# A change to a kernel

A Trainium2 kernel in raw Bass for eight cores. Each change is traced through the code before it is run; then its result is given, and at the end why.

## The inputs

From the reference program:

~~~python
kernel_name = 'mk_recurrent_d1_jaxref_1024_f14e6c'
~~~

The reference program's inputs, by name, type and shape, before any split over the cores:

~~~text
L0_attn_x: float32 [4, 4096, 1024]
L0_attn_Wq: float32 [1024, 1024]
L0_attn_bq: float32 [1024]
L0_attn_Wk: float32 [1024, 1024]
L0_attn_bk: float32 [1024]
L0_attn_Wv: float32 [1024, 1024]
L0_attn_bv: float32 [1024]
L0_attn_Wo: float32 [1024, 1024]
L0_attn_norm_w: float32 [64]
L0_ffn_gate_w: float32 [8, 1024]
L0_ffn_gate_b: float32 [8]
L0_ffn_expert_w: float32 [8, 1024, 1024]
L0_ffn_expert_b: float32 [8, 1024]
~~~

## The kernel

This version passes the check below. Parts that the changes do not touch are left out, as marked.

~~~python
import numpy as np
import ml_dtypes
import concourse.bass as bass
import concourse.mybir as mybir
from concourse.bass_utils import run_bass_kernel_spmd
from contextlib import ExitStack
F32 = mybir.dt.float32
BF16 = mybir.dt.bfloat16
U32 = mybir.dt.uint32
AF = mybir.ActivationFunctionType
ALU = mybir.AluOpType
AX = mybir.AxisListType
# ... lines 13 to 18 left out
def make_cfg(S=4096, D=1024, NH=16, NE=8):
# ... lines 20 to 29 left out
def build_program(cfg):
    nc = bass.Bass("TRN2", target_bir_lowering=False)
    S, D, KI, C2, RC = cfg["S"], cfg["D"], cfg["KI"], cfg["C2"], cfg["RC"]
    SO, RCO, NE, NQG = cfg["SO"], cfg["RCO"], cfg["NE"], cfg["NQG"]
    NG = S // 512
    NGO = SO // 512
    NTILE = (2 * SO + 127 * NE) // 128
# ... lines 37 to 44 left out
    gb_d = dt("gb", [128, NE], F32, kind="ExternalInput")
# ... lines 46 to 48 left out
    bv_d = dt("bv_bc", [128, D], F32, kind="ExternalInput")
# ... lines 50 to 53 left out
    mk_d = dt("masks_h", [2, 128, 128], BF16, kind="ExternalInput")
    rm_d = dt("rmat", [2, 128, 128], BF16, kind="ExternalInput")
    rt_d = dt("rtab", [128, 128], F32, kind="ExternalInput")
    ti_d = dt("tokid", [128, 4 * RCO], U32, kind="ExternalInput")
    s0_d = dt("slots0", [NTILE * 128, 2], U32, kind="ExternalInput")
    qsp_d = dt("qsp", [C2, 128, SO], BF16)
    ksp_d = dt("ksp", [C2, 128, S], BF16)
    vsp_d = dt("vsp", [C2, 128, S], BF16)
# ... lines 62 to 64 left out
    slot_d = dt("slots", [NTILE * 128, 2], U32)
    y_d = [dt(f"ysum{i}", [SO + 128, 512], F32) for i in range(2)]
    out_d = dt("out", [SO, D], F32, kind="ExternalOutput")
    tiles = []
    for g in range(NG):
        tiles += [(g, "K", q) for q in range(4)]
        if g < NGO:
            tiles += [(g, "Q", q) for q in range(4)]
        tiles += [(g, "V", r) for r in range(4)]
    NT = len(tiles)
    n_kq = np.cumsum([t[1] != "V" for t in tiles])
    n_q = np.cumsum([t[1] == "Q" for t in tiles])
    n_v = np.cumsum([t[1] == "V" for t in tiles])
    NKQ = int(n_kq[-1])
    last_q = max(n for n in range(NT) if tiles[n][1] == "Q")
    last_k = max(n for n in range(NT) if tiles[n][1] == "K")
# ... lines 81 to 83 left out
        for qg in range(NQG):
# ... lines 85 to 156 left out
    sem = lambda name: es.enter_context(nc.semaphore(name))
    with es:
# ... lines 159 to 162 left out
        sb2 = sbt("sb2", 33824, BF16)
        ident = sbt("ident", 128, BF16)
        ones4 = sbt("ones4", 4, BF16)
        masks = sbt("masks", 2 * 128, BF16)
        rmat = sbt("rmat", 2 * 128, BF16)
        rtab = sbt("rtab", 128, F32)
        tokid = sbt("tokid", 4 * RCO, U32)
        st_rs = sbt("st_rs", RC, F32)
        st_nb = sbt("st_nb", RC, F32)
        bqT = sbt("bqT", C2, F32)
        bkT = sbt("bkT", C2, F32)
        gb_bc = sbt("gb_bc", NE, F32)
        nw4 = sbt("nw4", 4, F32)
        bst = sbt("bst", 2 * 2 * 6, F32)
        mv = sbt("mv", 2 * 4 * 2, F32)
        lnv = sbt("lnv", 4, F32)
        vk = sbt("vk", 64, F32)
        rk2 = [sbt(f"rk2_{i}", 64, F32) for i in range(2)]
        gw_sb = sbt("gw_sb", KI * NE, BF16)
# ... lines 182 to 188 left out
        cst = sbt("cst", 4, F32)
        mkp = sbt("mkp", 2 * RCO * NE - NE, BF16)
        def f32(t, a, n):
            return t[:, a:a + 2 * n].bitcast(F32)
        wk, wv, wq = we[0:2], we[2:4], we[4:6]
        xnT = [we[6][:, :], we[7][:, :]]
        xbuf = [f32(we[8 + i // 2], 2048 * (i % 2), 1024) for i in range(8)]
        rope = [f32(we[12 + i], 0, 2048) for i in range(2)]
        tb = [f32(we[14 + i], 0, 2048) for i in range(2)]
# ... lines 198 to 205 stand in the diff
        RE = RCO * NE
        L, W, O1, O2, PRE, POS = (
            f32(sb2, 23552 + 2 * RE * i, RE) for i in range(6))
        XE = f32(sb2, 25088, NTILE * NE)
        TE = f32(sb2, 25712, NE * 16)
        TB = f32(sb2, 25968, NE * NE)
        MK = mkp[:, RE - NE:2 * RE - NE]
        M1, M2, R1, R2, DD, EX, DN, P1, P2 = (
            f32(sb2, 26224 + 2 * RCO * i, RCO) for i in range(9))
        CNT, TL, TS, TEND = (f32(sb2, 26512 + 16 * i, NE) for i in range(4))
# ... lines 216 to 222 stand in the diff
        xs = [sb2[:, 27680 + 1024 * i:28704 + 1024 * i] for i in range(2)]
        xsT = [sb2[:, 29728 + 1024 * i:30752 + 1024 * i] for i in range(2)]
        yst = [f32(sb2, 31776 + 1024 * i, 512) for i in range(2)]
        zero = f32(sb2, 27680, 1024)
        woT = sb2[:, 0:8192]
        xnr = [f32(sb2, 18432 + 2048 * i, 1024) for i in range(2)]
# ... lines 229 to 233 left out
        def pst(name, cols, dtp):
            return es.enter_context(nc.psum_tensor(name, [128, cols], dtp))
        p01, p23, p45 = (pst(n, 1024, F32) for n in ("p01", "p23", "p45"))
        p6 = pst("p6", 512, F32)
        pbt = pst("pbt", 1024, BF16)
        ptri = [p01, p23, p45]
        pz = p6
        pmo = pbt[:, :].bitcast(F32)
        s_id, s_const, s_bv, s_small, s_set, s_mk, s_rc = (
            sem(n) for n in ("ident", "const", "ld_bv", "small", "cst_set",
                             "ld_masks", "ld_routing"))
        s_wk = [sem(f"ld_wk{i}") for i in range(4)]
        s_wq = [sem(f"ld_wq{i}") for i in range(4)]
        s_wv = [sem(f"ld_wv{i}") for i in range(2)]
# ... lines 248 to 256 stand in the diff
        s_pj, s_sq, s_var, s_rot, s_add = (
            sem(n) for n in ("proj", "sq", "var", "rot", "added"))
        s_vk, s_rk = sem("vk"), sem("rk2")
        s_lq, s_rq = sem("rq_log"), sem("rq2")
        s_vb, s_vm = sem("v_biased"), sem("v_scaled")
        s_kst = [sem(f"kq_stored{i}") for i in range(4)]
        s_vout = [sem(f"v_stored{i}") for i in range(3)]
        s_rqo = [sem(f"rq_stored{i}") for i in range(2)]
        s_lg, s_le, s_rt, s_ge, s_rm = (
            sem(n) for n in ("logits", "logits_out", "routed", "gate_exp",
                             "prefix"))
        s_zf, s_sca, s_sid = sem("slots_set"), sem("slots"), sem("ld_slots")
# ... lines 269 to 274 stand in the diff
            sem(n) for n in ("scores", "act_sq", "dve_cp", "dve_sq",
                             "pool_sq", "masked", "av"))
        s_zc = sem("z_copied")
        s_zout = [sem(f"z_stored{i}") for i in range(2)]
        s_xg = [sem(f"ld_xs{i}") for i in range(2)]
        s_mt, s_mh, s_me = sem("xs_turned"), sem("half_tile"), sem("chunk_out")
        s_yo = [sem(f"y_stored{i}") for i in range(2)]
        s_yg = [sem(f"ld_y{i}") for i in range(4)]
        s_xc = [sem(f"ld_xc{i}") for i in range(4)]
        s_zr = sem("ld_z")
        s_eb, s_o = sem("bias_mm"), sem("o_mm")
        s_t2, s_sil, s_xr, s_s, s_pr = (
            sem(n) for n in ("gated_y", "silu", "xn_row", "s_row",
                             "gated"))
        s_fin = [sem(f"final{i}") for i in range(2)]
        s_out = [sem(f"out{i}") for i in range(4)]
# ... lines 291 to 296 left out
        def load_x(E, rc):
            if rc >= 8:
                E.wait_ge(s_xn, rc - 7)
# ... lines 300 to 302 left out
        def load_rope(E, g):
            if g >= 2:
                E.wait_ge(s_rot, 4 * int(n_kq[last_tile(g - 2)]))
            E.dma_start(
                out=rope[g % 2].rearrange("p (j r) -> p j r", j=4),
                in_=rope_d[:, :, g * 512:(g + 1) * 512].rearrange(
                    "j p r -> p j r")).then_inc(s_rope[g % 2], 16)
        def store_xn(E, rc):
# ... lines 311 to 316 stand in the diff
                E.wait_ge(s_av, first_step[(w - 1, 0)])
            E.dma_start(out=kTw[sl], in_=ksp_d[w, :, :]
                        ).then_inc(s_kv[sl], 16)
            E.dma_start(out=v_w[sl], in_=vsp_d[w, :, :]
                        ).then_inc(s_kv[sl], 16)
        def wait_projections(E):
            E.wait_ge(s_var, NKQ)
            E.wait_ge(s_gt, 2)
            E.wait_ge(s_rt, RT_END)
            for i in range(4):
                E.wait_ge(s_kst[i], 16 * (NKQ // 4))
                E.wait_ge(s_xno[i], 16 * RCO // 4)
            for i in range(3):
                E.wait_ge(s_vout[i], 16 * ((RC // 2 + 2 - i) // 3))
            for i in range(2):
                E.wait_ge(s_rqo[i], 16 * (2 * NGO))
        def load_q(E, n):
            w, qg = divmod(n, NQG)
            if n >= 4:
                E.wait_ge(s_sc, first_step[divmod(n - 3, NQG)])
            E.dma_start(out=qT[n % 4],
                        in_=qsp_d[w, :, qg * 512:(qg + 1) * 512]
                        ).then_inc(s_qT[n % 4], 16)
        def load_rqb(E, n):
            w, qg = divmod(n, NQG)
            if n >= 2:
                E.wait_ge(s_zc, n - 1)
            for u in range(2):
                E.dma_start(
                    out=rqb[n % 2][64 * u:64 * u + 64, :],
                    in_=rq2_d[2 * w + u:2 * w + u + 1,
                              qg * 512:(qg + 1) * 512]
                    .broadcast_to([64, 512])).then_inc(s_rqb[n % 2], 16)
        def store_z(E, n):
            w, qg = divmod(n, NQG)
            E.wait_ge(s_zc, n + 1)
            E.dma_start(out=zsp_d[w, :, qg * 512:(qg + 1) * 512],
# ... lines 354 to 369 left out
        def sync_program(E):
# ... lines 371 to 373 left out
                load_x(E, rc)
            E.dma_start(out=ones4[:, :], in_=o4_d[:, :]).then_inc(s_const, 16)
            E.dma_start(out=bqT[:, :], in_=bqT_d[:, :]).then_inc(s_const, 16)
# ... lines 377 to 402 stand in the diff
                    load_x(E, 4 * g + 8 + q)
                if kind != "V":
                    m = int(n_kq[n]) - 1
                    E.wait_ge(s_add, 2 * m + 2)
                    to = ksp_d if kind == "K" else qsp_d
# ... lines 408 to 411 left out
                    ).then_inc(s_kst[m % 4], 16)
                if kind == "Q":
# ... lines 414 to 418 left out
                if kind == "V":
                    rc = 4 * g + q
                    if q % 2 == 1:
                        j = rc // 2
                        E.wait_ge(s_vm, 2 * rc + 2)
                        E.dma_start(
                            out=vsp_d[:, :, j * 256:(j + 1) * 256].rearrange(
# ... lines 426 to 435 stand in the diff
                            out=sidx[:, :].rearrange("p (k o) -> p k o", o=2),
# ... lines 437 to 445 stand in the diff
                if b - 1 in start_of and start_of[b - 1] >= 1:
                    n = start_of[b - 1]
                    if n + 3 < NQ:
                        load_q(E, n + 3)
                if b - 3 in start_of and 1 <= start_of[b - 3] < NQ - 1:
                    load_rqb(E, start_of[b - 3] + 1)
# ... lines 452 to 465 left out
            for rc in range(RCO):
                E.wait_ge(s_fin[rc % 2], rc // 2 + 1)
                E.dma_start(out=out_d[rc * 128:(rc + 1) * 128, :],
                            in_=yo[rc % 4]).then_inc(s_out[rc % 4], 16)
                if rc + 4 < RCO:
# ... lines 471 to 482 stand in the diff
        def pe_slot_free(E, n):
            if n >= 3:
                if tiles[n - 3][1] == "V":
# ... lines 486 to 488 left out
                    E.wait_ge(s_rot, 4 * int(n_kq[n - 3]))
        def pe_kq(E, n):
# ... lines 491 to 497 stand in the diff
                for ki in range(KI):
                    mm = E.matmul(
                        ptri[n % 3][:, eo * 512:(eo + 1) * 512],
                        w[c // 4][:, c % 4 * D + ki * 128:
                                  c % 4 * D + ki * 128 + 128],
                        xnT[g % 2][:, ki * 512:(ki + 1) * 512],
                        start=(ki == 0), stop=(ki == KI - 1))
                mm.then_inc(s_pj, 1)
        def pe_var(E, n):
            g, kind, q = tiles[n]
            m = int(n_kq[n]) - 1
            if m == 0:
# ... lines 510 to 515 stand in the diff
                    if g == NGO + 1:
                        E.wait_ge(s_rt, RT_PRE)
                for b in range(4):
                    for eo in range(2):
                        mm = E.matmul(
                            p6[:, b * 16 + 4 * q:b * 16 + 4 * q + 4],
# ... lines 522 to 524 left out
            else:
# ... lines 526 to 530 left out
                for eo in range(2):
                    mm = E.matmul(p6[0:4, :], ones4[:, :],
                                  sqb[m % 3][:, eo * 512:(eo + 1) * 512],
                                  start=(eo == 0), stop=(eo == 1))
            mm.then_inc(s_var, 1)
        def pe_v(E, n):
# ... lines 537 to 540 left out
            for half in range(2):
                for ki in range(KI):
                    mm = E.matmul(
                        ptri[n % 3][:, half * 512:(half + 1) * 512],
                        xnT[g % 2][:, ki * 512 + r * 128:
                                   ki * 512 + r * 128 + 128],
                        wv[half][:, ki * 512:(ki + 1) * 512],
                        start=(ki == 0), stop=(ki == KI - 1))
                mm.then_inc(s_pj, 1)
        def pe_logits(E, g, r):
# ... lines 551 to 554 left out
            for ki in range(KI):
                mm = E.matmul(
                    p6[:, r * NE:(r + 1) * NE],
                    xnT[g % 2][:, ki * 512 + r * 128:
                               ki * 512 + r * 128 + 128],
                    gw_sb[:, ki * NE:(ki + 1) * NE],
                    start=(ki == 0), stop=(ki == KI - 1))
            if r == 3:
                mm.then_inc(s_lg, 1)
        def pe_prefix(E):
            E.wait_ge(s_vk, NGO + 1)
            E.wait_ge(s_rc, 48)
            E.wait_ge(s_rt, RT_MK)
            RE = RCO * NE
            E.matmul(p6[:, 128:128 + RE], rmat[:, 0:128], MK,
                     start=True, stop=False)
            for d in range(1, RCO):
                E.matmul(p6[:, 128:128 + RE], rmat[:, 128:256],
                         mkp[:, RE - NE - NE * d:2 * RE - NE - NE * d],
                         start=False, stop=(d == RCO - 1))
            for rc in range(RCO):
                mm = E.matmul(p6[:, 256:256 + NE], rmat[:, 128:256],
                              MK[:, rc * NE:(rc + 1) * NE],
                              start=(rc == 0), stop=(rc == RCO - 1))
# ... lines 579 to 585 stand in the diff
            for j in range(8):
                rc = 8 * h + j
                mm = E.transpose(pbt[0:NE, j * 128:(j + 1) * 128],
                                 gd[:, rc * NE:(rc + 1) * NE], ident[:, :])
            mm.then_inc(s_gT, 1)
        def pe_scores(E, i):
            w, qg, kn, kb, off, mask, who = steps[i]
# ... lines 593 to 600 stand in the diff
                else:
                    E.wait_ge(s_cpy, int(n_cpy[i - 3]))
            for u in range(2):
                mm = E.matmul(
                    ptri[i % 3][:, u * 512 + off:(u + 1) * 512],
                    kTw[w % 2][64 * u:64 * u + 64, kb * 128:(kb + 1) * 128],
                    qT[n % 4][64 * u:64 * u + 64, off:512],
                    start=True, stop=True, tile_position=(64 * u, 0))
            mm.then_inc(s_sc, 1)
        def pe_av(E, i):
            w, qg, kn, kb, off, mask, who = steps[i]
            n = w * NQG + qg
            if mask is not None:
                E.wait_ge(s_mask, int(n_mask[i]))
            elif who == "A":
                E.wait_ge(s_act, int(n_act[i]))
            elif who == "V":
                E.wait_ge(s_own, int(n_own_sq[i]))
            else:
# ... lines 620 to 625 stand in the diff
                    v_w[w % 2][:, kb * 128 + u * 64:kb * 128 + u * 64 + 64],
                    pat[i % 6][:, u * 512 + off:(u + 1) * 512],
                    start=(kn == 0), stop=(kn == last_kn[qg]),
                    tile_position=(0, 64 * u), skip_group_check=True)
            mm.then_inc(s_av, 1)
        def pe_turn(E, c):
# ... lines 632 to 635 left out
            for ki in range(KI):
                mm = E.transpose(pbt[:, ki * 128:(ki + 1) * 128],
                                 xs[k % 2][:, ki * 128:(ki + 1) * 128],
                                 ident[:, :])
            mm.then_inc(s_mt, 1)
        def pe_half(E, c, te):
            kind, k, half = chunks[c]
            at = [E.to_reg(te * 2 + WE_BASE + 8192 * (half * KI + ki))
                  for ki in range(KI)]
            E.wait_ge(s_me, c)
            for ki in range(KI):
                mm = E.matmul(pmo, xsT[k % 2][:, ki * 128:(ki + 1) * 128],
                              we[half * KI + ki][:, bass.ds(te, 512)],
                              start=(ki == 0), stop=(ki == KI - 1))
                E.free_register(at[ki])
            mm.then_inc(s_mh, 1)
        def tensor_program(E):
# ... lines 653 to 661 left out
                if n >= 1 and tiles[n - 1][1] != "V":
                    pe_var(E, n - 1)
                if g + 1 < NG:
                    if n + 1 < NT and kind != "V" and tiles[n + 1][1] == "V":
# ... lines 666 to 673 left out
                if tiles[n] == (NGO, "V", 1):
                    pe_prefix(E)
                if tiles[n] == (NG - 1, "K", 1):
                    pe_gates(E, 0)
                if tiles[n] == (NG - 1, "V", 0):
                    pe_gates(E, 1)
            E.wait_ge(s_vb, 2 * RC)
            E.wait_ge(s_sq, 2 * NKQ)
            E.wait_ge(s_rot, 4 * NKQ)
            E.wait_ge(s_vk, NG)
# ... lines 684 to 693 left out
            for b in range(len(chunk_at)):
# ... lines 695 to 700 left out
                for c in chunk_at[b]:
# ... lines 702 to 706 left out
                    else:
                        if c == 1:
                            E.wait_ge(s_we, 16 * 2 * KI)
# ... lines 710 to 715 left out
            for rc in range(RCO):
                if rc >= 1:
                    E.wait_ge(s_t2, rc)
                for half in range(2):
                    mm = E.matmul(p45[:, half * 512:(half + 1) * 512],
# ... lines 721 to 723 left out
                mm.then_inc(s_eb, 1)
# ... lines 725 to 730 left out
                for half in range(2):
                    for hp in range(C2):
                        mm = E.matmul(
                            ptri[rc % 2][:, half * 512:(half + 1) * 512],
                            zall[hp][:, rc * 128:(rc + 1) * 128],
                            woT[:, hp * D + half * 512:
# ... lines 737 to 756 stand in the diff
                    E.wait_ge(s_xno[rc % 4], 16 * (rc // 4))
            E.activation(xnbf[rc % 4], xbuf[rc % 8], AF.Identity,
                         scale=st_rs[:, rc:rc + 1], bias=st_nb[:, rc:rc + 1]
                         ).then_inc(s_xn, 1)
        def act_xnT(E, rc):
            g, r = divmod(rc, 4)
            E.wait_ge(s_tr, rc + 1)
            if g >= 2 and r == 0:
                E.wait_ge(s_pj, 2 * last_tile(g - 2) + 2)
                if g - 2 < NGO:
                    E.wait_ge(s_lg, g - 1)
            E.copy(xnT[g % 2].rearrange("p (k n) -> p k n", k=KI)
                   [:, :, r * 128:(r + 1) * 128],
                   pbt[:, :].rearrange("p (k n) -> p k n", k=KI)
                   ).then_inc(s_xnT, 1)
        def act_rope(E, g):
            E.wait_ge(s_rope[g % 2], 16 * (g // 2 + 1))
            for j in range(4):
                R = rope[g % 2][:, 512 * j:512 * j + 512]
                E.activation(R, R, AF.Copy, scale=nw4[:, j:j + 1]
                             ).then_inc(s_nw, 1)
        def act_square(E, n):
            g, kind, q = tiles[n]
            m = int(n_kq[n]) - 1
            b = bqT if kind == "Q" else bkT
            if m >= 3:
                E.wait_ge(s_var, m - 2)
            for eo in range(2):
                E.wait_ge(s_pj, 2 * n + eo + 1)
                E.activation(sqb[m % 3][:, eo * 512:(eo + 1) * 512],
                             ptri[n % 3][:, eo * 512:(eo + 1) * 512],
                             AF.Square, bias=b[:, 2 * q + eo:2 * q + eo + 1]
                             ).then_inc(s_sq, 1)
        def act_rq(E, n):
            k = int(n_q[n]) - 1
            E.wait_ge(s_var, int(n_kq[n]))
            if k >= 2:
                E.wait_ge(s_rq, k - 1)
            E.activation(lnq[k % 2][0:4, :], p6[0:4, :], AF.Ln,
                         bias=cst[0:4, 1:2], scale=cst[0:4, 2:3]
# ... lines 797 to 800 left out
            E.activation(rq2[k % 2][0:4, :], lnq[k % 2][0:4, :], AF.Exp,
                         scale=-1.0).then_inc(s_rq, 1)
        def act_gates(E, h):
            E.wait_ge(s_gT, h + 1)
            E.copy(gt_sb[0:NE, h * 1024:(h + 1) * 1024], pbt[0:NE, :]
# ... lines 806 to 815 left out
        def act_chunk(E, c):
            kind, k, half = chunks[c]
            if kind == "T":
                E.wait_ge(s_mt, k + 1)
                E.copy(xsT[k % 2], pbt[:, :]).then_inc(s_me, 1)
            else:
                j = int(n_half[c]) - 1
                E.wait_ge(s_mh, j + 1)
                if k >= 1:
                    E.wait_ge(s_yo[half], 16 * k)
                E.activation(yst[half], pmo, AF.Copy, scale=gate_of(k)
# ... lines 827 to 851 stand in the diff
                            act_norm(E, 4 * g + 7)
                    if kind == "V":
                        act_xnT(E, 4 * g + 4 + q)
                    if kind == "V" and q == 3:
                        act_rope(E, g + 1)
                if tiles[n] == (1, "K", 0):
# ... lines 858 to 862 left out
                    E.dma_start(out=xn_d[SO:SO + 128, :],
                                in_=sb2[:, 27680:28704]).then_inc(s_az, 16)
                if g in (1, 2) and kind == "K" and q in (1, 3):
# ... lines 866 to 870 left out
                if tiles[n] == (NGO, "V", 0):
                    E.wait_ge(s_rt, RT_DD)
                    E.activation(EX, DD, AF.Exp).then_inc(s_ge, 1)
                if tiles[n] == (NG - 1, "K", 2):
# ... lines 875 to 883 stand in the diff
                    if w >= 1 and w + 1 < C2:
                        load_kv(E, w + 1)
                if b < NB:
# ... lines 887 to 892 left out
            for rc in range(RCO):
# ... lines 894 to 896 left out
                E.activation(xnr[rc % 2], xc[rc % 4], AF.Identity,
                             scale=st_rs[:, rc:rc + 1],
                             bias=st_nb[:, rc:rc + 1]).then_inc(s_xr, 1)
                E.wait_ge(s_t2, rc + 1)
                E.activation(y1[rc], y1[rc], AF.Silu).then_inc(s_sil, 1)
        def dve_stats(E, rc):
            g, r = divmod(rc, 4)
            B = bst[:, 12 * (rc % 2):12 * (rc % 2) + 12]
            E.wait_ge(s_x[rc % 8], 16 * (rc // 8 + 1))
            if rc >= 2:
                E.wait_ge(s_mv, rc - 1)
            for h in range(2):
                E.bn_stats(B[:, 6 * h:6 * h + 6],
                           xbuf[rc % 8][:, 512 * h:512 * h + 512]
# ... lines 911 to 927 stand in the diff
            b = bqT if kind == "Q" else bkT
            if m == 0:
                E.wait_ge(s_const, 16 * 4)
# ... lines 931 to 933 left out
            for j in range(4):
# ... lines 935 to 937 left out
                E.scalar_tensor_tensor(
# ... lines 939 to 942 left out
                    ALU.add, ALU.mult).then_inc(s_rot, 1)
        def dve_rk2(E, g):
            n = [i for i in range(NT) if tiles[i] == (g, "K", 3)][0]
            E.wait_ge(s_var, int(n_kq[n]))
            E.tensor_scalar(vk[:, :], p6[:, 0:64], 1.0 / 64, EPS_RMS,
                            ALU.mult, ALU.add).then_inc(s_vk, 1)
# ... lines 949 to 952 left out
        def dve_v(E, n):
            g, kind, r = tiles[n]
            rc = 4 * g + r
            if rc == 0:
                E.wait_ge(s_bv, 32)
# ... lines 958 to 983 left out
        def dve_route_first(E):
            E.wait_ge(s_le, NGO)
            E.wait_ge(s_rc, 48)
# ... lines 987 to 1019 left out
        def dve_route_gates(E):
# ... lines 1021 to 1027 left out
            E.tensor_tensor(by_e(W), by_e(O1), over_e(g12[:, 0:RCO], RCO),
                            ALU.mult).then_inc(s_rt, 1)
            E.wait_ge(s_rt, 17)
            E.tensor_tensor(by_e(POS), by_e(O2),
                            over_e(g12[:, RCO:2 * RCO], RCO),
                            ALU.mult).then_inc(s_rt, 1)
            E.wait_ge(s_rt, 18)
            E.tensor_tensor(gd[:, :], W, POS, ALU.add).then_inc(s_rt, 1)
        def dve_route_counts(E):
            E.wait_ge(s_rm, 1)
            E.tensor_copy(CNT, p6[:, 256:256 + NE]).then_inc(s_rt, 1)
            E.tensor_copy(PRE, p6[:, 128:128 + RCO * NE]).then_inc(s_rt, 1)
# ... lines 1040 to 1048 left out
        def dve_route_places(E):
# ... lines 1050 to 1060 left out
            E.tensor_tensor(W, O1, POS, ALU.mult).then_inc(s_rt, 1)
# ... lines 1062 to 1064 left out
            E.tensor_tensor(W, O2, POS, ALU.mult).then_inc(s_rt, 1)
# ... lines 1066 to 1073 left out
        def dve_route_tiles(E):
# ... lines 1075 to 1081 left out
            E.tensor_scalar(tex[:, :], TX, NE - 1.0, 512.0,
                            ALU.min, ALU.mult).then_inc(s_rt, 1)
        def dve_step(E, i):
            off, who = steps[i][4], steps[i][6]
            P = both_heads(pat[i % 6], off)
            if who != "A":
# ... lines 1088 to 1092 left out
                if who == "V":
                    E.wait_ge(s_cpy, int(n_cpy[i]))
                    E.tensor_tensor(P, P, P, ALU.mult).then_inc(s_own, 1)
        def dve_z(E, n):
            w, qg = divmod(n, NQG)
            E.wait_ge(s_av, first_step[(w, qg)] + last_kn[qg] + 1)
# ... lines 1099 to 1103 left out
            else:
                E.wait_ge(s_mh, 2 * NTILE)
                z = zall[w][:, qg * 512:(qg + 1) * 512]
            E.tensor_tensor(z, pz[:, :], rqb[n % 2], ALU.mult
                            ).then_inc(s_zc, 1)
        def dve_chunk(E, c):
            kind, k, half = chunks[c]
            if kind == "T":
                E.wait_ge(s_mt, k + 1)
                E.tensor_copy(xsT[k % 2], pbt[:, :]).then_inc(s_me, 1)
            else:
# ... lines 1115 to 1118 left out
                E.tensor_single_scalar(yst[half], pmo, gate_of(k), ALU.mult
# ... lines 1120 to 1131 left out
        def vector_program(E):
            E.memset(cst[:, 0:1], EPS_LN).then_inc(s_set, 1)
            E.memset(cst[:, 1:2], EPS_RMS).then_inc(s_set, 1)
            E.memset(cst[:, 2:3], 1.0 / 64).then_inc(s_set, 1)
            E.memset(cst[:, 3:4], -0.5).then_inc(s_set, 1)
# ... lines 1137 to 1143 stand in the diff
                if kind == "V":
                    dve_v(E, n)
                else:
# ... lines 1147 to 1158 stand in the diff
                if tiles[n] == (NGO, "K", 1):
                    dve_route_first(E)
                if tiles[n] == (NGO, "K", 2):
                    dve_route_second(E)
                if tiles[n] == (NGO, "K", 3):
                    dve_route_both(E)
                if tiles[n] == (NGO, "V", 2):
                    dve_route_gates(E)
                if tiles[n] == (NGO, "V", 3):
                    dve_route_counts(E)
                if tiles[n] == (NGO + 1, "K", 0):
                    dve_route_places(E)
                if tiles[n] == (NGO + 1, "K", 1):
# ... lines 1172 to 1212 left out
        def gpsimd_program(E):
# ... lines 1214 to 1234 left out
            for n in range(NT):
                g, kind, q = tiles[n]
                if kind == "V":
# ... lines 1238 to 1242 left out
                    for half in range(2):
                        E.wait_ge(s_vb, 2 * rc + half + 1)
                        E.tensor_tensor(
# ... lines 1246 to 1254 left out
                            ALU.mult).then_inc(s_vm, 1)
                else:
# ... lines 1257 to 1259 left out
                    if m >= 4:
                        E.wait_ge(s_kst[m % 4], 16 * (m // 4))
# ... lines 1262 to 1267 left out
                if g in (NGO + 1, NGO + 2) and (kind, q) >= ("K", 1):
                    if sent == 0:
                        E.wait_ge(s_zf, 16)
                        E.wait_ge(s_rc, 48)
# ... lines 1272 to 1280 left out
                if tiles[n] == (NGO, "K", 1):
# ... lines 1282 to 1285 left out
            E.wait_ge(s_rot, 4 * NKQ)
            E.wait_ge(s_add, 2 * NKQ)
            E.wait_ge(s_sid, 16)
            E.wait_ge(s_az, 16 * 7)
            for i in range(4):
                E.wait_ge(s_xno[i], 16 * RCO // 4)
# ... lines 1292 to 1295 left out
            for b in range(len(chunk_at)):
                for i in (2 * b, 2 * b + 1):
# ... lines 1298 to 1305 left out
                    if mask is not None:
# ... lines 1307 to 1313 left out
                        if n_mask[i] == 1:
                            E.wait_ge(s_mk, 16)
# ... lines 1316 to 1349 left out
def _perm_blocks(cfg, parity):
    RC = cfg["RC"]
    return list(range(parity, RC, 2)) + list(range(1 - parity, RC, 2))
def _rope_tables(cfg, perm):
    S, DH = cfg["S"], 64
# ... lines 1355 to 1364 left out
def _consts(cfg, parity):
# ... lines 1366 to 1368 left out
    masks = np.zeros((2, 128, 128), np.float32)
    masks[0] = np.tril(np.ones((128, 128), np.float32)).T
    masks[1] = float(parity)
    rmat = np.stack([np.triu(np.ones((128, 128), np.float32), 1),
                     np.ones((128, 128), np.float32)])
    NE = cfg["NE"]
# ... lines 1375 to 1380 left out
    rtab = np.ascontiguousarray(np.broadcast_to(row[None, :], (128, 128)))
    tokid = np.zeros((128, 2, cfg["RCO"], 2), np.uint32)
# ... lines 1383 to 1388 left out
def _core_inputs(cfg, core, ins):
    S, D, KI, C2 = cfg["S"], cfg["D"], cfg["KI"], cfg["C2"]
    NE = cfg["NE"]
# ... lines 1392 to 1433 left out
    ident, ones4, masks, rmat, rtab, tokid, slots0 = _consts(cfg, parity)
# ... lines 1435 to 1441 left out
def _assemble(cfg, outs):
    S, D = cfg["S"], cfg["D"]
# ... lines 1444 to 1459 left out
~~~

## The check

Each version is built for the chip and then run in the instruction-level simulator with its race detector on. The run must end, and the outputs must be finite and agree with the reference within bounds. A version can fail by a data race, a semaphore race, a deadlock, NaN or inf, wrong values, a read of memory that it has not written, or a refusal by the build. The simulator fills memory that was never written with NaN and refuses most reads of bytes that still belong to an earlier tile.

## Change 1, to the kernel above

~~~diff
--- before.py
+++ after.py
@@ -198,8 +198,8 @@
         xnbf = [sb2[:, 1024 * i:1024 * i + 1024] for i in range(4)]
         sqb = [sb2[:, 4096 + 1024 * i:5120 + 1024 * i] for i in range(3)]
         kst = [sb2[:, 7168 + 1024 * i:8192 + 1024 * i] for i in range(4)]
-        vst = [sb2[:, a:a + 2048] for a in (11264, 29728, 31776)]
-        vtmp = [f32(sb2, 13312 + 2048 * i, 1024) for i in range(2)]
+        vst = [sb2[:, a:a + 2048] for a in (15360, 29728, 31776)]
+        vtmp = [f32(sb2, 11264 + 2048 * i, 1024) for i in range(2)]
         lnq = [f32(sb2, 17408 + 1024 * i, 512) for i in range(2)]
         rq2 = [f32(sb2, 19456 + 1024 * i, 512) for i in range(2)]
         bv_bc = f32(sb2, 21504, D)
@@ -216,7 +216,7 @@
         TX = f32(sb2, 26576, NTILE)
         kTw = [sb2[:, 8192 * i:8192 * i + 4096] for i in range(2)]
         v_w = [sb2[:, 8192 * i + 4096:8192 * i + 8192] for i in range(2)]
-        qT = [sb2[:, 16384 + 512 * i:16896 + 512 * i] for i in range(4)]
+        qT = [sb2[:, a:a + 512] for a in (17408, 17920, 16384, 16896)]
         pat = [sb2[:, 18432 + 1024 * i:19456 + 1024 * i] for i in range(6)]
         rqb = [f32(sb2, 24576 + 1024 * i, 512) for i in range(2)]
         zst = [sb2[:, 26656 + 512 * i:27168 + 512 * i] for i in range(2)]
@@ -248,9 +248,10 @@
         s_wo = sem("ld_wo")
         s_we = sem("ld_we")
         s_x = [sem(f"ld_x{i}") for i in range(8)]
-        s_bst, s_mv, s_lnl, s_rs, s_nb, s_xn, s_tr, s_xnT = (
+        s_bst, s_mv, s_lnl, s_rs, s_nb, s_xn, s_tr, s_xnT, s_xnV = (
             sem(n) for n in ("ln_stats", "ln_mv", "ln_log", "ln_rs", "ln_nb",
-                             "ln_xn", "transposed", "xnT"))
+                             "ln_xn", "transposed", "xnT", "xnT_by_dve"))
+        s_warm = sem("table_warm")
         s_xno = [sem(f"xn_stored{i}") for i in range(4)]
         s_rope = [sem(f"ld_rope{i}") for i in range(2)]
         s_nw = sem("rope_scaled")
@@ -269,6 +270,8 @@
         s_z0, s_az = sem("zeros"), sem("sums_zeroed")
         s_gT, s_gt = sem("gate_turned"), sem("gate_T")
         s_kv = [sem(f"ld_kv{i}") for i in range(2)]
+        s_k0 = [sem(f"ld_first_k{i}") for i in range(NQG)]
+        s_v0 = [sem(f"ld_first_v{i}") for i in range(NQG)]
         s_qT = [sem(f"ld_q{i}") for i in range(4)]
         s_rqb = [sem(f"ld_rqb{i}") for i in range(2)]
         s_sc, s_act, s_cpy, s_own, s_pool, s_mask, s_av = (
@@ -311,6 +314,15 @@
             E.wait_ge(s_xn, rc + 1)
             E.dma_start(out=xn_d[rc * 128:(rc + 1) * 128, :],
                         in_=xnbf[rc % 4]).then_inc(s_xno[rc % 4], 16)
+        def quarter(t, j):
+            return t.rearrange("p (h c) -> p h c", h=2)[
+                :, :, j * 512:(j + 1) * 512]
+        def load_first_k(E, j):
+            E.dma_start(out=quarter(kTw[0], j), in_=quarter(ksp_d[0], j)
+                        ).then_inc(s_k0[j], 16)
+        def load_first_v(E, j):
+            E.dma_start(out=quarter(v_w[0], j), in_=quarter(vsp_d[0], j)
+                        ).then_inc(s_v0[j], 16)
         def load_kv(E, w):
             sl = w % 2
             if w >= 2:
@@ -377,26 +389,36 @@
             E.dma_start(out=bkT[:, :], in_=bkT_d[:, :]).then_inc(s_const, 16)
             E.dma_start(out=nw4[:, :], in_=nw_d[:, :]).then_inc(s_const, 16)
             load_rope(E, 0)
-            E.dma_start(out=bv_bc, in_=bv_d[:, :]).then_inc(s_bv, 16)
-            E.dma_start(out=gb_bc[:, :], in_=gb_d[:, :]).then_inc(s_bv, 16)
             for rc in range(4, 8):
                 load_x(E, rc)
-            load_rope(E, 1)
-            E.dma_start(
-                out=masks[:, :].rearrange("p (c q) -> p c q", c=2),
-                in_=mk_d.rearrange("c p q -> p c q")
-            ).then_inc(s_mk, 16)
-            E.dma_start(
-                out=rmat[:, :].rearrange("p (c q) -> p c q", c=2),
-                in_=rm_d.rearrange("c p q -> p c q")
-            ).then_inc(s_rc, 16)
-            E.dma_start(out=rtab[:, :], in_=rt_d[:, :]).then_inc(s_rc, 16)
-            E.dma_start(out=tokid[:, :], in_=ti_d[:, :]).then_inc(s_rc, 16)
-            E.dma_start(out=slot_d.rearrange("(p k) o -> p (k o)", p=128),
-                        in_=s0_d.rearrange("(p k) o -> p (k o)", p=128)
-                        ).then_inc(s_zf, 16)
             for r in range(4):
                 store_xn(E, r)
+            def later(E, n):
+                if tiles[n] == (0, "K", 0):
+                    E.dma_start(out=bv_bc, in_=bv_d[:, :]).then_inc(s_bv, 16)
+                    E.dma_start(out=gb_bc[:, :], in_=gb_d[:, :]
+                                ).then_inc(s_bv, 16)
+                if tiles[n] == (0, "Q", 0):
+                    load_rope(E, 1)
+                if tiles[n] == (1, "K", 0):
+                    E.dma_start(
+                        out=rmat[:, :].rearrange("p (c q) -> p c q", c=2),
+                        in_=rm_d.rearrange("c p q -> p c q")
+                    ).then_inc(s_rc, 16)
+                    E.dma_start(out=rtab[:, :], in_=rt_d[:, :]
+                                ).then_inc(s_rc, 16)
+                if tiles[n] == (1, "K", 2):
+                    E.dma_start(out=tokid[:, :], in_=ti_d[:, :]
+                                ).then_inc(s_rc, 16)
+                    E.dma_start(
+                        out=slot_d.rearrange("(p k) o -> p (k o)", p=128),
+                        in_=s0_d.rearrange("(p k) o -> p (k o)", p=128)
+                    ).then_inc(s_zf, 16)
+                if tiles[n] == (1, "Q", 0):
+                    E.dma_start(
+                        out=masks[:, :].rearrange("p (c q) -> p c q", c=2),
+                        in_=mk_d.rearrange("c p q -> p c q")
+                    ).then_inc(s_mk, 16)
             for n in range(NT):
                 g, kind, q = tiles[n]
                 if kind == "K" and 4 * g + 8 + q < RC:
@@ -426,10 +448,26 @@
                                 "w p c -> p w c"),
                             in_=vst[j % 3].rearrange("p (w c) -> p w c", w=C2)
                         ).then_inc(s_vout[j % 3], 16)
+                    if g == NG - 1 and q == 1:
+                        E.wait_ge(s_tr, RC)
+                        E.wait_ge(s_var, NKQ)
+                        for i in range(4):
+                            E.wait_ge(s_xno[i], 16 * RCO // 4)
+                            E.wait_ge(s_kst[i], 16 * (NKQ // 4))
+                        load_first_k(E, 0)
+                        load_q(E, 0)
+                        for j in range(3):
+                            if j >= 1:
+                                load_first_k(E, j)
+                            load_first_v(E, j)
+                        load_first_k(E, 3)
+                        load_q(E, 1)
                     if g + 1 < NGO:
                         store_xn(E, 4 * g + 4 + q)
                     if q == 3 and g + 2 < NG:
                         load_rope(E, g + 2)
+                later(E, n)
+                if kind == "V":
                     if g == NG - 2 and q == 3:
                         E.wait_ge(s_sca, 16 * 2 * RCO)
                         E.dma_start(
@@ -437,9 +475,10 @@
                             in_=slot_d.rearrange("(k p) o -> p k o", p=128)
                         ).then_inc(s_sid, 16)
             wait_projections(E)
-            for n in range(2):
-                load_q(E, n)
-                load_rqb(E, n)
+            load_first_v(E, 3)
+            load_rqb(E, 0)
+            load_kv(E, 1)
+            load_rqb(E, 1)
             for n in range(2, 4):
                 load_q(E, n)
             for b in range(len(chunk_at) + 2):
@@ -471,12 +510,18 @@
                     load_xc(E, rc + 4)
             for i in range(4):
                 E.wait_ge(s_out[i], 16 * (RCO // 4))
+        def turned(rc):
+            return pbt[:, :] if rc >= 4 or rc % 2 == 0 else p6[:, :].bitcast(BF16)
         def pe_transposes(E, rc):
             E.wait_ge(s_xn, rc + 1)
-            if rc >= 1:
-                E.wait_ge(s_xnT, rc)
+            if rc == 2:
+                E.wait_ge(s_xnT, 1)
+            elif rc == 3:
+                E.wait_ge(s_xnV, 1)
+            elif rc >= 4:
+                E.wait_ge(s_xnT, rc - 2)
             for ki in range(KI):
-                mm = E.transpose(pbt[:, ki * 128:(ki + 1) * 128],
+                mm = E.transpose(turned(rc)[:, ki * 128:(ki + 1) * 128],
                                  xnbf[rc % 4][:, ki * 128:(ki + 1) * 128],
                                  ident[:, :])
             mm.then_inc(s_tr, 1)
@@ -491,7 +536,9 @@
             g, kind, q = tiles[n]
             w, s_load = (wk, s_wk) if kind == "K" else (wq, s_wq)
             E.wait_ge(s_load[q], 16)
-            E.wait_ge(s_xnT, 4 * g + 4)
+            E.wait_ge(s_xnT, 4 * g + 2)
+            if g == 0:
+                E.wait_ge(s_xnV, 2)
             pe_slot_free(E, n)
             for eo in range(2):
                 c = 2 * q + eo
@@ -510,6 +557,8 @@
                 E.wait_ge(s_const, 16 * 4)
             E.wait_ge(s_sq, 2 * m + 2)
             if kind == "K":
+                if m == 0:
+                    E.wait_ge(s_xnV, 2)
                 if q == 0 and g >= 1:
                     E.wait_ge(s_vk, g)
                     E.wait_ge(s_le, min(g, NGO))
@@ -579,7 +628,7 @@
             mm.then_inc(s_rm, 1)
         def pe_gates(E, h):
             if h == 0:
-                E.wait_ge(s_xnT, RC)
+                E.wait_ge(s_xnT, RC - 2)
                 E.wait_ge(s_rt, RT_GD)
             else:
                 E.wait_ge(s_gt, 1)
@@ -593,8 +642,10 @@
             n = w * NQG + qg
             if kn == 0:
                 E.wait_ge(s_qT[n % 4], 16 * (n // 4 + 1))
-                if qg == 0:
-                    E.wait_ge(s_kv[w % 2], 32 * (w // 2 + 1))
+                if w == 0:
+                    E.wait_ge(s_k0[qg], 16)
+                elif qg == 0:
+                    E.wait_ge(s_kv[w % 2], 32 * ((w - 1) // 2 + w % 2))
             if i >= 3:
                 if steps[i - 3][6] == "A":
                     E.wait_ge(s_act, int(n_act[i - 3]))
@@ -620,6 +671,8 @@
                 E.wait_ge(s_pool, int(n_pool[i]))
             if kn == 0 and n >= 1:
                 E.wait_ge(s_zc, n)
+            if kn == 0 and w == 0:
+                E.wait_ge(s_v0[qg], 16)
             for u in range(2):
                 mm = E.matmul(
                     pz[64 * u:64 * u + 64, off:512],
@@ -737,20 +790,28 @@
                                 hp * D + half * 512 + 512],
                             start=(hp == 0), stop=(hp == C2 - 1))
                 mm.then_inc(s_o, 1)
+        def after_ln(g):
+            return g + 4
+        def act_rstd_first(E, r):
+            E.wait_ge(s_mv, r + 1)
+            E.activation(lnv[:, r:r + 1], mv[:, 2 * r + 1:2 * r + 2], AF.Ln,
+                         bias=cst[:, 0:1]).then_inc(s_lnl, 1)
+            E.wait_ge(s_lnl, r + 1)
+            E.activation(st_rs[:, r:r + 1], lnv[:, r:r + 1], AF.Exp,
+                         scale=cst[:, 3:4]).then_inc(s_rs, 1)
         def act_rstd(E, g):
             V = mv[:, 8 * (g % 2):8 * (g % 2) + 8].rearrange(
                 "p (r t) -> p r t", t=2)
             E.wait_ge(s_mv, 4 * g + 4)
-            if g >= 1:
-                E.wait_ge(s_rs, g)
+            E.wait_ge(s_rs, after_ln(g - 1))
             E.activation(lnv[:, :], V[:, :, 1], AF.Ln, bias=cst[:, 0:1]
                          ).then_inc(s_lnl, 1)
-            E.wait_ge(s_lnl, g + 1)
+            E.wait_ge(s_lnl, after_ln(g))
             E.activation(st_rs[:, 4 * g:4 * g + 4], lnv[:, :], AF.Exp,
                          scale=cst[:, 3:4]).then_inc(s_rs, 1)
         def act_norm(E, rc):
             g = rc // 4
-            E.wait_ge(s_nb, g + 1)
+            E.wait_ge(s_nb, rc + 1 if g == 0 else after_ln(g))
             if rc >= 4:
                 E.wait_ge(s_tr, rc - 3)
                 if rc - 4 < RCO:
@@ -827,25 +888,32 @@
                              ).then_inc(s_me, 1)
         def scalar_program(E):
             E.wait_ge(s_set, 5)
-            act_rstd(E, 0)
+            E.activation(lnv[:, 0:1], cst[:, 2:3], AF.Ln).then_inc(s_warm, 1)
+            E.wait_ge(s_warm, 1)
             for r in range(4):
+                act_rstd_first(E, r)
                 act_norm(E, r)
-            for r in range(4):
-                act_xnT(E, r)
+                if r == 1:
+                    act_xnT(E, 0)
+            act_xnT(E, 2)
             E.wait_ge(s_const, 16 * 4)
             act_rope(E, 0)
             for n in range(NT):
                 g, kind, q = tiles[n]
+                if tiles[n] == (0, "Q", 3):
+                    act_norm(E, 4)
+                    act_norm(E, 5)
                 if kind != "V":
                     act_square(E, n)
                 if n >= 1 and tiles[n - 1][1] == "Q":
                     act_rq(E, n - 1)
+                if tiles[n] == (0, "Q", 2):
+                    act_rstd(E, 1)
+                if tiles[n] in ((0, "V", 0), (0, "V", 1)):
+                    act_norm(E, 6 + q)
                 if g + 1 < NG:
-                    if kind == "K" and q == (3 if g == 0 else 0):
+                    if kind == "K" and q == 0 and g >= 1:
                         act_rstd(E, g + 1)
-                    if kind == "K" and q == 3 and g == 0:
-                        for r in range(4):
-                            act_norm(E, 4 + r)
                     if kind == "K" and q >= 1 and g >= 1:
                         act_norm(E, 4 * g + 3 + q)
                         if q == 3:
@@ -875,9 +943,6 @@
                     act_gates(E, 0)
                 if tiles[n] == (NG - 1, "V", 1):
                     act_gates(E, 1)
-            wait_projections(E)
-            load_kv(E, 0)
-            load_kv(E, 1)
             for b in range(len(chunk_at)):
                 if b - 3 in start_of and start_of[b - 3] % NQG == 0:
                     w = start_of[b - 3] // NQG
@@ -911,17 +976,28 @@
                            ).then_inc(s_bst, 1)
             E.wait_ge(s_bst, 2 * rc + 2)
             if g >= 2:
-                E.wait_ge(s_nb, g - 1)
+                E.wait_ge(s_nb, after_ln(g - 2))
             E.bn_aggr(mv[:, 8 * (g % 2) + 2 * r:8 * (g % 2) + 2 * r + 2],
                       B.rearrange("p (h s) -> p h s", h=2)
                       ).then_inc(s_mv, 1)
         def dve_nb(E, g):
             V = mv[:, 8 * (g % 2):8 * (g % 2) + 8].rearrange(
                 "p (r t) -> p r t", t=2)
-            E.wait_ge(s_rs, g + 1)
+            E.wait_ge(s_rs, after_ln(g))
             E.scalar_tensor_tensor(st_nb[:, 4 * g:4 * g + 4], V[:, :, 0],
                                    -1.0, st_rs[:, 4 * g:4 * g + 4],
                                    ALU.mult, ALU.mult).then_inc(s_nb, 1)
+        def dve_nb_first(E, r):
+            E.wait_ge(s_rs, r + 1)
+            E.scalar_tensor_tensor(st_nb[:, r:r + 1], mv[:, 2 * r:2 * r + 1],
+                                   -1.0, st_rs[:, r:r + 1],
+                                   ALU.mult, ALU.mult).then_inc(s_nb, 1)
+        def dve_xnT(E, rc):
+            E.wait_ge(s_tr, rc + 1)
+            E.tensor_copy(xnT[0].rearrange("p (k n) -> p k n", k=KI)
+                          [:, :, rc * 128:(rc + 1) * 128],
+                          turned(rc).rearrange("p (k n) -> p k n", k=KI)
+                          ).then_inc(s_xnV, 1)
         def dve_rot(E, n):
             g, kind, q = tiles[n]
             m = int(n_kq[n]) - 1
@@ -1137,7 +1213,9 @@
             E.memset(mkp[:, 0:RCO * NE - NE], 0.0).then_inc(s_set, 1)
             for r in range(4):
                 dve_stats(E, r)
-            dve_nb(E, 0)
+                dve_nb_first(E, r)
+            dve_xnT(E, 1)
+            dve_xnT(E, 3)
             E.memset(zero, 0.0).then_inc(s_z0, 1)
             for n in range(NT):
                 g, kind, q = tiles[n]
@@ -1147,12 +1225,13 @@
                     dve_rot(E, n)
                 if n >= 1 and tiles[n - 1][1:] == ("K", 3):
                     dve_rk2(E, g)
-                if g == 0 and kind == "K":
-                    dve_stats(E, 4 + q)
+                if g == 0 and kind == "Q" and q < 2:
+                    dve_stats(E, 4 + 2 * q)
+                    dve_stats(E, 5 + 2 * q)
                 if g + 2 < NG and kind == "V":
                     dve_stats(E, 4 * g + 8 + q)
-                if (g + 1 < NG and kind == "K"
-                        and q == (3 if g == 0 else 0)):
+                if (g + 1 < NG and q == (2 if g == 0 else 0)
+                        and kind == ("Q" if g == 0 else "K")):
                     dve_nb(E, g + 1)
                 if g < NGO and kind == "V" and q == 3:
                     dve_logits(E, g)
~~~

### Trace

Step 1. Hunks in order.
- 198: `vst[0]` moves to 15360..17408; `vtmp` to 11264..15360.
- 216: `qT` 0..3 at 17408, 17920, 16384, 16896.
- 248: `s_xnV`, `s_warm` added.
- 269: `s_k0`, `s_v0`, NQG of each.
- 311: `quarter`, `load_first_k`, `load_first_v` for pair 0.
- 377: constant loads move into `later`.
- 426, 437: first loads at (NG-1, "V", 1); after `wait_projections`, `load_first_v(3)`, rqb, `load_kv(1)`.
- 471, 491, 510, 579: transposes of rc 1 and 3 go to `p6`; `s_xnT`/`s_xnV` waits change.
- 593, 620: scores and av wait on `s_k0`/`s_v0`; `s_kv` count becomes `32 * ((w - 1) // 2 + w % 2)`.
- 737, 827: per-block rstd for g=0, warm activation, moved norms.
- 875: ACT loses `wait_projections`, `load_kv(0)`, `load_kv(1)`.
- 911 to 1158: DVE nb per block, `dve_xnT`, moved stats.

Step 2. Layout. `xnbf` 0..4096, `sqb` 4096..7168, `kst` 7168..11264, `vtmp` 11264..15360, `vst[0]` 15360..17408, `lnq` 17408..19456. No two of these overlap, and the total is unchanged. Each `qT` entry is 512 wide and disjoint from the others.

Step 3. Startup counts. With S=4096, NG=8, SO=2048 gives NGO=4, RC=32, RCO=16. The first group gives `s_lnl`, `s_rs` and `s_nb` four increments each, later groups one each. `after_ln(0)`=4, `after_ln(1)`=5, `after_ln(7)`=11 match. In `act_rstd(1)` the wait is `s_rs` 4, then `s_lnl` 5. `dve_stats` for g=2 waits `s_nb` 4, covering the group-0 readers of `mv`. The warm activation reads `cst[:, 2:3]` after `s_set` 5 and its `lnv` write is ordered by `s_warm` 1. These agree.

Step 4. Transposes. rc=0 uses pbt, rc=1 uses p6, rc=2 pbt after `s_xnT` 1, rc=3 p6 after `s_xnV` 1, rc=4 pbt after `s_xnT` 2, which is the ACT copy of rc=2. rc=31 waits 29, the copy of rc=30. The ACT total is 30, so `pe_gates` waiting `RC - 2` matches. `p6` as BF16 is 1024 columns, one 2 KiB bank, with whole aligned pairs. DVE reads it, which is legal. `pe_kq` waits `s_xnV` 2 at g=0 before `pe_var` can write p6. Does PE, ACT, DVE loop? ACT does norm 0, norm 1, xnT 0, norm 2, norm 3, xnT 2; DVE does nb 0..3, then xnT 1 and 3. PE transpose 2 needs xnT 0, transpose 3 needs DVE xnT 1. No cycle. The waits inside `pe_v` are left out.

Step 5. Moved norms at g=0. DVE stats 4,5 at (0,Q,0), 6,7 at (0,Q,1); `act_rstd(1)` at (0,Q,2) waits `s_mv` 8; `dve_nb(1)` follows rot in (0,Q,2) and waits `s_rs` 5. ACT norm 4 at (0,Q,3) waits `s_nb` 5. The DVE rotation of tile 6 needs PE's projection of tile 6 and ACT's squares of it, and ACT issues these before `act_rstd(1)`. Norms 6 and 7 at (0,V,0) and (0,V,1) precede `act_xnT` of 4 and 5. The printed lines close without a deadlock.

Step 6. Constants. `s_bv` 32 comes from (0,K,0), before rc 0 of V; `s_rc` 48 from (1,K,0) and (1,K,2), before g=NGO; rope 1 at (0,Q,0), used by `act_rope(1)` at (0,V,3). Full counts are waited for, so shared semaphores hold.

Step 7. First loads. Sync at (7,V,1) waits `s_tr` 32, `s_var` 48, `s_xno`, `s_kst` at 192. `kTw[0]` 0..4096 replaces xnbf, whose transposes and stores are done. `v_w[0]` 4096..8192 replaces sqb and `kst[0]`, also done. The first loads of V for j=0..2 read `vsp_d` columns j*512..+512 in both halves: half one ends at rc 11, half two covers blocks 16..27. Were those V stores complete? The blocks up to 27 come from stores j=0..13 in `vst[j % 3]`, on `s_vout`. Sync here waits on no `s_vout`. Reuse of a vst slot by GpSimd normally waits on the earlier store; those lines (1238 to 1254) are left out. Sync has seen `s_vm` for rc 29, the write of j=14 into `vst[2]`, so with such reuse waits stores up to j=11 would be implied. Stores j=12 and 13 (rc 24..27, read by `load_first_v(2)`) have no printed completion wait that sync inherits. j=12 would be implied only by the reuse for j=15, which comes later. The Trainium skill's page on DMA says a DMA reading what an earlier one wrote must wait on its semaphore, queue order being no substitute. That is a DRAM race on `vsp_d`.

Step 8. ACT without `wait_projections`. Step 1 of attention writes `pat[1]` at 19456..20480, the bytes of `rq2[0]`. The last `rq2` stores (k=14, 15) are counted in `s_rqo`, and the only printed waiter for their full count is `wait_projections`, now passed by sync after the first loads. PE lines 684 to 693 are left out, so this stays a suspicion.

Step 9. The `s_kv` count. Pair 0 no longer increments `s_kv[0]`; its loads go to `s_k0`/`s_v0`. Each `load_kv(w)` gives 32 to `s_kv[w % 2]`. For w=1: (0)//2+1=1, wait 32, correct. For w=2: (1)//2+0=0, so the wait is `s_kv[0] >= 0`, whereas `load_kv(2)` brings it from 0 to 32. For w=3: 1+1=2, wait 64, correct. For w=4: 3//2+0=1, wait 32, one load short. C2 is D/128=8, so w=2, 4 and 6 run.

Step 10. Does anything else order `load_kv(2)` before PE's reads of `kTw[0]` and `v_w[0]`? ACT issues it at the b-3 place for w=1, after `s_av`. For the scores of w=2, `load_kv(2)` shows complete only through its semaphore. ACT's later increments show issue, not landing. The next load of the slot is for w=4. `s_v0` covers w=0 only. The scores of w=2 therefore read bytes that the DMA writes with no order between them. This holds on every schedule.

Step 11. Weighing. The DRAM race of step 7 is met first and rests partly on unseen reuse waits. The race of step 9 is certain from printed lines. Both are of one kind. The data would probably have landed in time, since the load is issued well ahead, so wrong values are less likely than the detector's report. Forecast: a data race.

Verdict before the run: it fails with a data race (chance of passing: 3 in 100).

### Result

The version failed with a data race.

~~~text
RaceCondition: Single-core race (core 0)
READ(s_sb2) without proper synchronization with prior op WRITE(s_sb2) that updates ld_kv0 to 16, but this READ only waited on ld_kv0 >= 0. The prior op is SDMA packets on HWDGE queue of Activation (qActDynamicHW) engines 0,1,2,3,4,5,6,7,8,9,10,11,12,13,14,15 (#7 on engine 0).
Prior Instruction I-12412 : ACT DMACopy out=[dt.bfloat16@s_sb2_set:[[33824, 128], [1, 4096]]] in=[dt.bfloat16@ksp_set+1048576:[[4096, 128], [1, 4096]]] queue=qActDynamicHW mode=Copy oob_is_err=True cce_op=AluOpType.bypass single_packet=False ant_dge_precooked=True  update:S[ld_kv0]+=16
Current Instruction I-3501 :  PE Matmult out=[dt.float32@p23_set:[[1024, 128], [1, 512]]] in=[dt.bfloat16@s_sb2_set+17408:[[33824, 64], [1, 512]], dt.bfloat16@s_sb2_set:[[33824, 64], [1, 128]]] start_tensor_calc=True stop_tensor_calc=True tile_size=(64, 128) tile_position=(0, 0) 
~~~

## Trying a fix

Step 9's fault: source offset +1048576 is pair 2 of `ksp_d`, and `ld_kv0 >= 0` is its zero count, in `pe_scores`. Slot 0 needs 32, 64, 96 for pairs 2, 4, 6. Step 7's missing `s_vout` waits before `load_first_v` are mended too.

~~~diff
--- before.py
+++ after.py
@@ -457,4 +457,6 @@
                         load_first_k(E, 0)
                         load_q(E, 0)
+                        for i in range(3):
+                            E.wait_ge(s_vout[i], 16 * ((RC // 2 + 1 - i) // 3))
                         for j in range(3):
                             if j >= 1:
@@ -646,5 +648,5 @@
                     E.wait_ge(s_k0[qg], 16)
                 elif qg == 0:
-                    E.wait_ge(s_kv[w % 2], 32 * ((w - 1) // 2 + w % 2))
+                    E.wait_ge(s_kv[w % 2], 32 * ((w + 1) // 2))
             if i >= 3:
                 if steps[i - 3][6] == "A":
~~~

The score waits become 32, 32, 64, 64, 96, 96, 128 for pairs 1 to 7, the full counts of each slot. The three `s_vout` waits ask for 80 each, covering V stores 0 to 14, all issued earlier by the same engine; store 15 is issued after them, so no deadlock or count race follows. The run already passed the takeover by ACT in pair 0. What remains is a hidden fault in the later pairs or the left-out tail. Chance of passing: 88 in 100.

The patched version passed the check.

The run confirms the new score count: the fault is cured and the quarter loads stay. The patched version was not run on a chip. The three `s_vout` waits are not proven by it, since the failing run had passed `load_first_v(2)` without a report on `vsp_d`. They hold the first V loads, and the K and Q loads queued behind them, until store 14 has landed, although those V loads read only stores up to 13.

## Why change 1 failed

The deciding rule is in the Trainium skill's DMA page: only the full semaphore increment shows that the data has landed. The waits on `s_av` in `load_kv` protect the slot's earlier readers, not its new ones.

Before the change `load_kv(0)` gave slot 0 its first 32, so `32 * (w // 2 + 1)` was the true total for even and odd windows alike. A chip has no such order either in the failing version. It could read stale K or V, although the load is issued about a window ahead; this was not run on a chip.

The trace in hindsight. The forecast of a data race was right. Steps 9 and 10 decided it, naming the slot, the zero wait at w = 2 and the missing order. Step 9's shortage at w = 4 recounts; w = 6 is short as well, 64 against 96.

Step 11 is false in "The DRAM race of step 7 is met first": the report was on the K slot in SBUF, at a point where pair 0 had already been read.

Step 7 goes too far in "That is a DRAM race on `vsp_d`", and the try repeats it when it calls the `s_vout` waits missing. Sync also waits for all four `s_kst` at 192, which needs the K stores of group 7, and sync issues those after V stores 12 and 13. By the DMA page, each engine's semaphore increment lands only after that engine's earlier writes. If each of those K stores runs on all 16 engines, its full count also shows that V stores 12 and 13 have landed. The lines that shape the K stores are left out, so the race is neither shown nor excluded by the printed code, and no run reported it. The added `s_vout` waits make the order explicit; they are not shown to be needed. Step 8 (`rq2` bytes under `pat[1]`) rests on left-out PE lines. The patched version leaves it as it was and passes; the printed lines alone do not settle it for a chip.

To carry over. When the first load of a double-buffered slot moves to other semaphores, recount each slot's remaining increments and evaluate the new wait formula for the first few even and odd windows. A wait of 0 on a DMA semaphore orders nothing.
